# Four-bank rotation for the expert matmuls, earlier gating, and a re-ordered load and store schedule in the ViT tower

A Trainium2 kernel in raw Bass, reviewed for correctness before it was run.

## The reference

~~~python
import numpy as np
import jax
import jax.numpy as jnp
def _softmax(x, axis=-1):
    return jax.nn.softmax(x, axis=axis)
def _gelu(x):
    return jax.nn.gelu(x, approximate=True)
def _silu(x):
    return jax.nn.silu(x)
def _sigmoid(x):
    return jax.nn.sigmoid(x)
def _layernorm(x, axis=-1, eps=1e-05):
    m = jnp.mean(x, axis=axis, keepdims=True)
    v = jnp.var(x, axis=axis, keepdims=True)
    return (x - m) / jnp.sqrt(v + eps)
def _scatter_add(tgt, idx, src, axis=0):
    return tgt.at[idx].add(src)
def _segment_sum(src, seg, n):
    return jax.ops.segment_sum(src, seg, n)
kernel_name = 'mk_vit_tower_d1_tok_img512_r4_c966cf'
def setup_inputs(seed: int=0):
    np.random.seed(seed)
    _w = jnp.asarray
    def _rec_inputs():
        import jax
        import jax.numpy as jnp
        _rk = jax.random.key(seed)
        x = -0.000147625 + 0.999875 * jax.random.normal(jax.random.fold_in(_rk, 1), (64, 3, 224, 224), jnp.float32)
        return x
    x = _rec_inputs()
    def _L0_tok_setup():
        import jax, jax.numpy as jnp
        import numpy as np
        N_PATCHES = 8
        PATCH = 28
        C = 3
        IN_D = C * PATCH * PATCH
        HID = 128
        SEQ = N_PATCHES * N_PATCHES + 1
        def _positional_embedding(seq_len, dim):
            i = np.arange(seq_len)[:, None].astype(np.float32)
            j = np.arange(dim)[None, :].astype(np.float32)
            ang = i / np.power(100000.0, j / dim)
            pe = np.where(j % 2 == 0, np.sin(ang), np.cos(ang))
            return jnp.asarray(pe, dtype=jnp.float32)
        key = jax.random.key(seed)
        k1, k2, k3, k4 = jax.random.split(key, 4)
        B = 64
        X = jax.random.normal(k1, (B, C, 224, 224), dtype=jnp.float32)
        bound = 1.0 / np.sqrt(IN_D)
        W = jax.random.uniform(k2, (HID, IN_D), minval=-bound, maxval=bound, dtype=jnp.float32)
        b = jax.random.uniform(k3, (HID,), minval=-bound, maxval=bound, dtype=jnp.float32)
        class_token = jax.random.uniform(k4, (1, HID), dtype=jnp.float32)
        pos_embed = _positional_embedding(SEQ, HID)
        return {'X': X, 'W': W, 'b': b, 'class_token': class_token, 'pos_embed': pos_embed}
    _L0_tok_all = _L0_tok_setup()
    _L0_tok_in = {k: v for k, v in _L0_tok_all.items() if k in ('W', 'b', 'class_token', 'pos_embed')}
    del _L0_tok_all
    def _L0_attn_setup():
        import jax, jax.numpy as jnp
        import numpy as np
        D_MODEL = 128
        N_HEADS = 8
        D_HEAD = D_MODEL // N_HEADS
        EPS = 1e-06
        def _split_heads(t, B, S):
            return t.reshape(B, S, N_HEADS, D_HEAD).transpose(0, 2, 1, 3)
        def _reference_tuple_inner(x, Wq, bq, Wk, bk, Wv, bv, Wo, bo):
            B, S, _ = x.shape
            q = _split_heads(x @ Wq.T + bq, B, S)
            k = _split_heads(x @ Wk.T + bk, B, S)
            v = _split_heads(x @ Wv.T + bv, B, S)
            q = jax.nn.relu(q)
            k = jax.nn.relu(k)
            k_sum = k.sum(axis=-1, keepdims=True)
            attn = jnp.einsum('bhnd,bhmd->bhnm', q, k) / (k_sum + EPS)
            attn = jax.nn.softmax(attn, axis=-1)
            out = jnp.einsum('bhnm,bhmd->bhnd', attn, v)
            out = out.transpose(0, 2, 1, 3).reshape(B, S, D_MODEL)
            return (out @ Wo.T + bo, attn)
        key = jax.random.key(seed)
        ks = jax.random.split(key, 9)
        B, S = (2, 512)
        scale = 0.02
        x = jax.random.normal(ks[0], (B, S, D_MODEL), dtype=jnp.float32)
        Wq = jax.random.normal(ks[1], (D_MODEL, D_MODEL), dtype=jnp.float32) * scale
        Wk = jax.random.normal(ks[2], (D_MODEL, D_MODEL), dtype=jnp.float32) * scale
        Wv = jax.random.normal(ks[3], (D_MODEL, D_MODEL), dtype=jnp.float32) * scale
        Wo = jax.random.normal(ks[4], (D_MODEL, D_MODEL), dtype=jnp.float32) * scale
        bq = jax.random.normal(ks[5], (D_MODEL,), dtype=jnp.float32) * scale
        bk = jax.random.normal(ks[6], (D_MODEL,), dtype=jnp.float32) * scale
        bv = jax.random.normal(ks[7], (D_MODEL,), dtype=jnp.float32) * scale
        bo = jax.random.normal(ks[8], (D_MODEL,), dtype=jnp.float32) * scale
        return {'x': x, 'Wq': Wq, 'bq': bq, 'Wk': Wk, 'bk': bk, 'Wv': Wv, 'bv': bv, 'Wo': Wo, 'bo': bo}
    _L0_attn_all = _L0_attn_setup()
    _L0_attn_in = {k: v for k, v in _L0_attn_all.items() if k in ('Wq', 'bq', 'Wk', 'bk', 'Wv', 'bv', 'Wo', 'bo')}
    del _L0_attn_all
    def _L0_ffn_setup():
        import jax, jax.numpy as jnp
        import numpy as np
        B, T, C = (8, 256, 128)
        H = 256
        G, EG = (2, 4)
        E = G * EG
        K = 2
        LN_EPS = 1e-05
        def _swiglu(x):
            a, b = jnp.split(x, 2, axis=-1)
            return jax.nn.silu(a) * b
        key = jax.random.key(seed)
        ks = jax.random.split(key, 8)
        n = lambda k, shape, s: jax.random.normal(k, shape, dtype=jnp.float32) * s
        return {'x': n(ks[0], (B, T, C), 1.0), 'ln_scale': jnp.ones((C,), jnp.float32), 'ln_bias': jnp.zeros((C,), jnp.float32), 'shared_in_w': n(ks[1], (2 * H, C), 0.02), 'shared_out_w': n(ks[2], (C, H), 0.02), 'shared_out_b': jnp.zeros((C,), jnp.float32), 'expert_in_w': n(ks[3], (2 * H, C), 0.02), 'expert_out_weight': n(ks[4], (E, C, H), 0.02), 'expert_out_bias': jnp.zeros((E, C), jnp.float32), 'group_gate_w': n(ks[5], (G, C), 0.02), 'expert_gate_w': n(ks[6], (E, C), 0.02), 'group_bias': jnp.zeros((G,), jnp.float32), 'expert_bias': jnp.zeros((E,), jnp.float32)}
    _L0_ffn_all = _L0_ffn_setup()
    _L0_ffn_in = {k: v for k, v in _L0_ffn_all.items() if k in ('ln_scale', 'ln_bias', 'shared_in_w', 'shared_out_w', 'shared_out_b', 'expert_in_w', 'expert_out_weight', 'expert_out_bias', 'group_gate_w', 'expert_gate_w', 'group_bias', 'expert_bias')}
    del _L0_ffn_all
    return {'x': x, 'L0_tok_W': _L0_tok_in['W'], 'L0_tok_b': _L0_tok_in['b'], 'L0_tok_class_token': _L0_tok_in['class_token'], 'L0_tok_pos_embed': _L0_tok_in['pos_embed'], 'L0_attn_Wq': _L0_attn_in['Wq'], 'L0_attn_bq': _L0_attn_in['bq'], 'L0_attn_Wk': _L0_attn_in['Wk'], 'L0_attn_bk': _L0_attn_in['bk'], 'L0_attn_Wv': _L0_attn_in['Wv'], 'L0_attn_bv': _L0_attn_in['bv'], 'L0_attn_Wo': _L0_attn_in['Wo'], 'L0_attn_bo': _L0_attn_in['bo'], 'L0_ffn_ln_scale': _L0_ffn_in['ln_scale'], 'L0_ffn_ln_bias': _L0_ffn_in['ln_bias'], 'L0_ffn_shared_in_w': _L0_ffn_in['shared_in_w'], 'L0_ffn_shared_out_w': _L0_ffn_in['shared_out_w'], 'L0_ffn_shared_out_b': _L0_ffn_in['shared_out_b'], 'L0_ffn_expert_in_w': _L0_ffn_in['expert_in_w'], 'L0_ffn_expert_out_weight': _L0_ffn_in['expert_out_weight'], 'L0_ffn_expert_out_bias': _L0_ffn_in['expert_out_bias'], 'L0_ffn_group_gate_w': _L0_ffn_in['group_gate_w'], 'L0_ffn_expert_gate_w': _L0_ffn_in['expert_gate_w'], 'L0_ffn_group_bias': _L0_ffn_in['group_bias'], 'L0_ffn_expert_bias': _L0_ffn_in['expert_bias']}
def reference(x, L0_tok_W, L0_tok_b, L0_tok_class_token, L0_tok_pos_embed, L0_attn_Wq, L0_attn_bq, L0_attn_Wk, L0_attn_bk, L0_attn_Wv, L0_attn_bv, L0_attn_Wo, L0_attn_bo, L0_ffn_ln_scale, L0_ffn_ln_bias, L0_ffn_shared_in_w, L0_ffn_shared_out_w, L0_ffn_shared_out_b, L0_ffn_expert_in_w, L0_ffn_expert_out_weight, L0_ffn_expert_out_bias, L0_ffn_group_gate_w, L0_ffn_expert_gate_w, L0_ffn_group_bias, L0_ffn_expert_bias):
    import jax
    import jax.numpy as jnp
    def _L0_tok_ref(X, W, b, class_token, pos_embed):
        import jax, jax.numpy as jnp
        import numpy as np
        N_PATCHES = 8
        PATCH = 28
        C = 3
        IN_D = C * PATCH * PATCH
        HID = 128
        SEQ = N_PATCHES * N_PATCHES + 1
        def _positional_embedding(seq_len, dim):
            i = np.arange(seq_len)[:, None].astype(np.float32)
            j = np.arange(dim)[None, :].astype(np.float32)
            ang = i / np.power(100000.0, j / dim)
            pe = np.where(j % 2 == 0, np.sin(ang), np.cos(ang))
            return jnp.asarray(pe, dtype=jnp.float32)
        B = X.shape[0]
        patches = X.reshape(B, C, N_PATCHES, PATCH, N_PATCHES, PATCH)
        patches = patches.transpose(0, 2, 4, 1, 3, 5).reshape(B, N_PATCHES * N_PATCHES, IN_D)
        tokens = jnp.einsum('bpi,hi->bph', patches, W) + b
        cls = jnp.broadcast_to(class_token[None, :, :], (B, 1, HID))
        tokens = jnp.concatenate([cls, tokens], axis=1)
        return tokens * pos_embed[None, :, :]
    def _L0_attn_ref(x, Wq, bq, Wk, bk, Wv, bv, Wo, bo):
        import jax, jax.numpy as jnp
        import numpy as np
        D_MODEL = 128
        N_HEADS = 8
        D_HEAD = D_MODEL // N_HEADS
        EPS = 1e-06
        def _split_heads(t, B, S):
            return t.reshape(B, S, N_HEADS, D_HEAD).transpose(0, 2, 1, 3)
        def _reference_tuple_inner(x, Wq, bq, Wk, bk, Wv, bv, Wo, bo):
            B, S, _ = x.shape
            q = _split_heads(x @ Wq.T + bq, B, S)
            k = _split_heads(x @ Wk.T + bk, B, S)
            v = _split_heads(x @ Wv.T + bv, B, S)
            q = jax.nn.relu(q)
            k = jax.nn.relu(k)
            k_sum = k.sum(axis=-1, keepdims=True)
            attn = jnp.einsum('bhnd,bhmd->bhnm', q, k) / (k_sum + EPS)
            attn = jax.nn.softmax(attn, axis=-1)
            out = jnp.einsum('bhnm,bhmd->bhnd', attn, v)
            out = out.transpose(0, 2, 1, 3).reshape(B, S, D_MODEL)
            return (out @ Wo.T + bo, attn)
        return _reference_tuple_inner(x, Wq, bq, Wk, bk, Wv, bv, Wo, bo)[0]
    def _L0_ffn_ref(x, ln_scale, ln_bias, shared_in_w, shared_out_w, shared_out_b, expert_in_w, expert_out_weight, expert_out_bias, group_gate_w, expert_gate_w, group_bias, expert_bias):
        import jax, jax.numpy as jnp
        import numpy as np
        B, T, C = (8, 256, 128)
        H = 256
        G, EG = (2, 4)
        E = G * EG
        K = 2
        LN_EPS = 1e-05
        def _swiglu(x):
            a, b = jnp.split(x, 2, axis=-1)
            return jax.nn.silu(a) * b
        Bx, Tx, Cx = x.shape
        S = Bx * Tx
        flat = x.reshape(S, Cx)
        mu = flat.mean(-1, keepdims=True)
        var = ((flat - mu) ** 2).mean(-1, keepdims=True)
        flat = (flat - mu) * jax.lax.rsqrt(var + LN_EPS) * ln_scale + ln_bias
        h_shared = _swiglu(flat @ shared_in_w.T)
        out_shared = h_shared @ shared_out_w.T + shared_out_b
        g_logits = flat @ group_gate_w.T + group_bias
        g_idx = jnp.argmax(g_logits, axis=-1)
        e_logits = (flat @ expert_gate_w.T).reshape(S, G, EG)
        e_sel = jnp.take_along_axis(e_logits, g_idx[:, None, None], axis=1)[:, 0, :]
        e_sel = e_sel + expert_bias.reshape(G, EG)[g_idx]
        e_probs = jax.nn.softmax(e_sel, axis=-1)
        topv, topi = jax.lax.top_k(e_probs, K)
        topv = topv / (topv.sum(-1, keepdims=True) + 1e-08)
        disp = g_idx[:, None] * EG + topi
        h_expert = _swiglu(flat @ expert_in_w.T)
        rows = jnp.arange(S)[:, None]
        comb = jnp.zeros((S, E), flat.dtype).at[rows, disp].add(topv)
        cnt = jnp.zeros((S, E), flat.dtype).at[rows, disp].add(1.0)
        routed = cnt @ expert_out_bias
        for e in range(E):
            routed = routed + comb[:, e:e + 1] * (h_expert @ expert_out_weight[e].T)
        return (out_shared + routed).reshape(Bx, Tx, Cx)
    h = _L0_tok_ref(x, L0_tok_W, L0_tok_b, L0_tok_class_token, L0_tok_pos_embed)
    h = h + _L0_attn_ref(_layernorm(h, axis=-1), L0_attn_Wq, L0_attn_bq, L0_attn_Wk, L0_attn_bk, L0_attn_Wv, L0_attn_bv, L0_attn_Wo, L0_attn_bo)
    h = h + _L0_ffn_ref(_layernorm(h, axis=-1), L0_ffn_ln_scale, L0_ffn_ln_bias, L0_ffn_shared_in_w, L0_ffn_shared_out_w, L0_ffn_shared_out_b, L0_ffn_expert_in_w, L0_ffn_expert_out_weight, L0_ffn_expert_out_bias, L0_ffn_group_gate_w, L0_ffn_expert_gate_w, L0_ffn_group_bias, L0_ffn_expert_bias)
    return h
_drawn_inputs = setup_inputs
def setup_inputs(seed=0):
    import zlib
    import numpy as np
    out = dict(_drawn_inputs(seed))
    spreads = {'L0_ffn_ln_scale': (1.0, 0.2),
     'L0_ffn_ln_bias': (0.0, 0.1),
     'L0_ffn_shared_out_b': (0.0, 0.1),
     'L0_ffn_expert_out_bias': (0.0, 0.1),
     'L0_ffn_group_bias': (0.0, 0.1),
     'L0_ffn_expert_bias': (0.0, 0.1)}
    factors = {'L0_attn_Wq': 4.228,
     'L0_attn_bq': 7.216,
     'L0_attn_Wk': 3.932,
     'L0_attn_bk': 25.755,
     'L0_ffn_shared_in_w': 2.724,
     'L0_ffn_shared_out_w': 2.737,
     'L0_ffn_expert_in_w': 3.761,
     'L0_ffn_expert_out_weight': 3.749}
    for name, (base, spread) in spreads.items():
        noise = np.random.default_rng([zlib.crc32(name.encode()), seed]).standard_normal(out[name].shape)
        drawn = base * np.exp(spread * noise) if base else spread * noise
        out[name] = jnp.asarray(drawn.astype(out[name].dtype))
    for name, factor in factors.items():
        out[name] = (out[name] * factor).astype(out[name].dtype)
    return out
~~~

## The kernel before

This version passed the check below.

Parts that the change does not touch are left out, as marked.

~~~python
from contextlib import ExitStack
import numpy as np
import concourse.bass as bass
from concourse import mybir
F32 = mybir.dt.float32
F32R = mybir.dt.float32r
ALU = mybir.AluOpType
ACT = mybir.ActivationFunctionType
AX = mybir.AxisListType
IMAGES, CHANNELS, SIDE, GRID = 64, 3, 224, 8
PATCH = SIDE // GRID
NPATCH = GRID * GRID
SEQ = NPATCH + 1
D = 128
IN_D = CHANNELS * PATCH * PATCH
NMAIN = IN_D // 128
NTAIL = IN_D - NMAIN * 128
GROUP_IMAGES = 8
GROUPS = IMAGES // GROUP_IMAGES
TOK = GROUP_IMAGES * NPATCH
TILES = TOK // 128
HEADS, DH = 8, 16
HP = HEADS // 2
H = 256
HC = H // 128
EXPERTS, EG = 8, 4
NGATE = 2 + EXPERTS
ATTN_EPS = 1e-6
LN_EPS = 1e-5
AHEAD = 6
PIECES = [(j, j + 3) for j in range(0, NMAIN, 3)]
C_ID, C_PAR, C_TRI, C_THR, C_HROW, C_HMASK, C_PMASK = 0, 128, 130, 146, 150, 158, 286
C_B2, C_HEAD = 302, 304
NCONST = 312
# ... lines 35 to 48 left out
class Event:
    def __init__(self, ctx, nc, name, per=1):
        self.sem = ctx.enter_context(nc.semaphore(name))
# ... lines 52 to 57 left out
def vit_tower(nc, A, out):
    ctx = ExitStack()
    with ctx:
        def sb(name, shape, dt=F32):
            return ctx.enter_context(nc.sbuf_tensor(name, shape, dt))
        def ps(name, shape):
            return ctx.enter_context(nc.psum_tensor(name, shape, F32))
# ... lines 65 to 186 left out
        acc = ps("acc", [128, 512])
        scores = ps("scores", [128, 2, 512])
        B0 = ps("B0", [128, 512])
        B1 = ps("B1", [128, 512])
        O = ps("O", [128, 512])
        C0 = ps("C0", [128, 512])
        C1 = ps("C1", [128, 512])
        w_piece = [ev(f"w_piece{i}", 0) for i in range(len(PIECES))]
        w_first, w_row, w_ffn = ev("w_first", 0), ev("w_row", 0), ev("w_ffn", 0)
        x_in = [ev(f"x_in{i}", 16) for i in range(len(PIECES) + 1)]
        x_used = ev("x_used", len(PIECES))
# ... lines 198 to 207 left out
        v_full, v_done = ev("v_full"), ev("v_done", 2)
        s_full, max_done, sub_done = ev("s_full", TILES), ev("max_done", TILES), ev("sub_done", TILES)
        exp_done, psum_done = ev("exp_done", 2 * TILES), ev("psum_done", TILES)
        sum_done, rec_done = ev("sum_done", 2), ev("rec_done", 2)
# ... lines 212 to 226 left out
        silu_done, hid_done = ev("silu_done", 4), ev("hid_done", 4)
        sh_full, ysh_done = ev("sh_full"), ev("ysh_done")
        e_full, prod_done = ev("e_full", 2 * TILES), ev("prod_done", 2 * TILES)
        tree1_done, tree2_done, tree_done = ev("tree1_done", TILES), ev("tree2_done", TILES), ev("tree_done", TILES)
        yout_done = ev("yout_done")
# ... lines 232 to 235 left out
        POOL_INIT = 4
        first_loads = [(w_patch_tail[:, :], A["w_patch_tail"]), (tok_b[:, :], A["tok_b"]), (pos_t[:, :], A["pos_t"]),
                       (const[:, :], A["const"])]
        row_loads = [(cls_row, A["cls_row"].to_broadcast([128, D])), (pos0_row, A["pos0_row"].to_broadcast([128, D])),
# ... lines 240 to 243 left out
                     (ln_scale[:, :], A["ln_scale"]), (ln_bias[:, :], A["ln_bias"])]
        ffn_loads = [(w_in_raw[0][:, :], A["w_in"][:, 0]), (w_in_raw[1][:, :], A["w_in"][:, 1]),
                     (w_eout_raw[0][:, :, :], A["w_eout"][:, 0].rearrange("p (a e) d -> p a (e d)", e=EG)),
                     (w_eout_raw[1][:, :, :], A["w_eout"][:, 1].rearrange("p (a e) d -> p a (e d)", e=EG)),
# ... lines 248 to 252 left out
        FIRST, ROW, FFN = 16 * len(first_loads), 16 * len(row_loads), 16 * len(ffn_loads)
        def groups(engine, body):
            body(0, 0)
            body(1, 1)
            with engine.Fori(2, GROUPS - 3, 2) as g:
                body(g, 0)
                body(g + 1, 1)
            body(GROUPS - 2, 0)
            body(GROUPS - 1, 1)
        def has_next(g):
            return not (isinstance(g, int) and g == GROUPS - 1)
        def has_last(g):
            return not (isinstance(g, int) and g == 0)
        def out_rows(g, b2):
            rows = out.rearrange("(g t b) n d -> g b n t d", t=TILES, b=2)
            return rows[bass.ds(g, 1), b2, 1:SEQ, :, :].rearrange("g n t d -> (g n) t d")
        def prob_bank(p):
            return (B0, B1, B0, B0)[p]
        def ffn_banks(k):
            return (C0, C1) if k % 2 == 0 else (scores[:, 0, :], scores[:, 1, :])
        block = ctx.enter_context(nc.Block())
        @block.sync
        def _(sp):
            def load_x(g):
                for i, (a, b) in enumerate(PIECES):
                    need(sp, x_used, g - 1, i + 1)
                    src = A["x_main"][bass.ds(g, 1), :, a:b, :].rearrange("g p j t -> (g p) j t")
                    sp.dma_start(x_main[:, a:b, :], src).then_inc(x_in[i].sem, 16)
                need(sp, acc_full, g - 1)
                src = A["x_tail"][bass.ds(g, 1), :, :].rearrange("g p t -> (g p) t")
                sp.dma_start(x_tail[:, :], src).then_inc(x_in[-1].sem, 16)
            def store(g):
                need(sp, yout_done, g)
                for b2 in range(2):
                    sp.dma_start(out_rows(g, b2), y_out[64 * b2:64 * b2 + 64, :].rearrange("n (t d) -> n t d", d=D))\
                        .then_inc(stored.sem, 16)
            load_x(0)
            def body(g, par):
                if has_next(g):
                    load_x(g + 1)
                if has_last(g):
                    store(g - 1)
                else:
                    for dst, src in ffn_loads:
                        sp.dma_start(dst, src).then_inc(w_ffn.sem, 16)
            groups(sp, body)
            store(GROUPS - 1)
            need(sp, yout_done, GROUPS)
            sp.dma_start(out[:, 0, :], y_out[0:IMAGES, 0:D]).then_inc(stored.sem, 16)
            sp.wait_ge(stored.sem, 32 * GROUPS + 16)
        @block.tensor
        def _(pe):
            mm = nc.tensor.matmul
            def transposes(dst, tiles, rows=128):
                for t, src in enumerate(tiles):
                    last = nc.tensor.transpose(dst[0:rows, t * 128:(t + 1) * 128], src, ident)
                return last
            def patch(g, j0, j1):
                if j0 == 0:
                    need(pe, hT_done, g - 1)
                for j in range(j0, j1):
                    for i, (a, _) in enumerate(PIECES):
                        if j == a:
                            need(pe, x_in[i], g)
                            if isinstance(g, int) and g == 0:
                                pe.wait_ge(w_piece[i].sem, 16)
                    if j < NMAIN:
                        last = mm(acc[:, :], w_patch[:, j, :], x_main[:, j, :], start=(j == 0), stop=False)
                        if any(j == b - 1 for _, b in PIECES):
                            last.then_inc(x_used.sem, 1)
                    else:
                        need(pe, x_in[-1], g)
                        mm(acc[:, :], w_patch_tail[:, :], x_tail[:, :], start=False, stop=True)\
# ... lines 326 to 334 left out
            def k_proj(g):
                need(pe, hnt_done, g)
                need(pe, zt_done, g - 1)
                mm(B1[:, :], wk[:, :], hn_t[:, :], start=True, stop=True).then_inc(k_full.sem, 1)
            def q_proj(g):
                need(pe, h2_done, g - 1)
                for t in range(TILES):
# ... lines 342 to 358 left out
            def score(g, p):
                if p == 0:
                    need(pe, q_done, g)
                    if has_last(g):
                        need(pe, hid_done, g - 1)
                else:
                    need(pe, sub_done, g, p)
                for b2 in range(2):
                    b = 2 * p + b2
                    last = mm(scores[:, b2, 0:HP * SEQ], q_mask[:, b, :, :].rearrange("p e n -> p (e n)"),
                              k_bd[:, b, :, :].rearrange("p h m -> p (h m)"), start=True, stop=True)
                last.then_inc(s_full.sem, 1)
            def prob_transpose(g, p):
                need(pe, exp_done, g, 2 * p + 2)
                dst = prob_bank(p)
                if p == 0:
                    need(pe, v_done, g)
                elif p == 1:
                    need(pe, q_done, g)
                else:
                    need(pe, pt_done, g, (1, 3)[p - 2])
                transposes(dst, [probs[p % 2][:, hp, :] for hp in range(HP)]).then_inc(pt_full.sem, 1)
            def prob_v(g, p):
                need(pe, pt_done, g, p + 1)
                if p == 0:
                    need(pe, v_done, g)
                    need(pe, cscore_done, g)
                elif p == 2:
                    need(pe, o1_done, g, 2)
                for hp in range(HP):
# ... lines 389 to 392 left out
            def attn_transpose(g):
                need(pe, attn_done, g)
                need(pe, pt_done, g, 2)
                if has_last(g):
                    need(pe, cnt_done, g - 1)
                transposes(B1, [attn_nat[:, t].rearrange("p h e d -> p (h e d)") for t in range(TILES)])\
                    .then_inc(ot_full.sem, 1)
            def out_proj(g):
                need(pe, ot_done, g)
                need(pe, pt_done, g)
                if has_next(g):
                    need(pe, nat_done, g + 1)
                for t in range(TILES):
# ... lines 406 to 408 left out
            def z_transpose(g):
                need(pe, z_done, g)
                if has_next(g):
                    need(pe, hnt_done, g + 1)
                transposes(B1, [z_nat[:, t * 128:(t + 1) * 128] for t in range(TILES)]).then_inc(zt_full.sem, 1)
            def gates(g, tiles, rows):
                need(pe, zt_done, g)
                need(pe, prod_done, g - 1)
                for t in range(tiles):
                    last = mm(C0[0:rows, t * NGATE:(t + 1) * NGATE], z_t[:, t * 128:t * 128 + rows], w_gate[:, :],
                              start=True, stop=True)
                last.then_inc(g_full.sem, 1)
            def ffn_in(g, k, n):
                net, c = k // 2, k % 2
                a_bank, b_bank = ffn_banks(k)
                if k == 0:
                    need(pe, route_step, g, 2)
                    need(pe, prod_done, g - 1)
                elif k == 1 and isinstance(g, int) and g == GROUPS:
                    need(pe, hid_done, g - 1)
                elif k == 1:
                    need(pe, sub_done, g)
                else:
                    need(pe, hid_done, g, k - 1)
                need(pe, zlo_done, g)
# ... lines 434 to 439 left out
            def counts(g, tiles, rows):
                need(pe, count_done, g)
                if isinstance(g, int) and g >= GROUPS - 1:
                    need(pe, zt_done, g)
                else:
                    need(pe, pt_done, g + 1, 2)
                for t in range(tiles):
                    last = nc.tensor.transpose(B1[0:EXPERTS + 1, t * 128:t * 128 + rows], count[0:rows, t, :],
                                               ident[0:rows, 0:rows])
                last.then_inc(cnt_full.sem, 1)
            def shared_out(g, t, rows, final):
                if t == 0:
                    need(pe, hid_done, g)
                    need(pe, cnt_done, g)
                cols = slice(t * 128, t * 128 + rows)
                dst = C0[0:rows, t * D:(t + 1) * D]
                for c in range(HC):
                    mm(dst, hidden[:, c, cols], w_sout[:, c, :], start=(c == 0), stop=False)
                last = mm(dst, count_t[:, cols], out_bias[:, :], start=False, stop=True)
                if final:
                    last.then_inc(sh_full.sem, 1)
            def expert(g, u, rows):
                t, half = u // 2, u % 2
                if u == 1:
                    need(pe, ysh_done, g)
                elif u >= 2:
                    need(pe, prod_done, g, u - 1)
                if u == 0:
                    need(pe, hlo_done, g)
                dst = (C1, C0)[half]
                cols = slice(t * 128, t * 128 + rows)
                for c in range(HC):
                    w_hi, w_lo = (w[:, c, half * EG:(half + 1) * EG, :].rearrange("p e d -> p (e d)")
                                  for w in (w_eout_hi, w_eout_lo))
                    h_hi, h_lo = hidden_hi[:, c, cols], hidden_lo[:, c, cols]
                    mm(dst[0:rows, :], h_hi, w_hi, start=(c == 0), stop=False)
                    mm(dst[0:rows, :], h_hi, w_lo, start=False, stop=False)
                    last = mm(dst[0:rows, :], h_lo, w_hi, start=False, stop=(c == HC - 1))
                last.then_inc(e_full.sem, 1)
            patch(0, 0, 9)
            pe.wait_ge(w_first.sem, FIRST)
            pe.wait_ge(w_row.sem, ROW)
            pe.wait_ge(hcls_step.sem, 4)
            nc.tensor.transpose(B1[:, 0:128], hn_cls[:, :], ident).then_inc(cpe.sem, 1)
            patch(0, 9, 11)
            pe.wait_ge(cact.sem, 1)
            mm(O[:, 0:128], hn_cls_t[:, :], wq[:, :], start=True, stop=True)
            mm(O[:, 128:256], hn_cls_t[:, :], wk[:, :], start=True, stop=True)
            mm(O[:, 256:384], hn_cls_t[:, :], wv[:, :], start=True, stop=True)
            mm(O[:, 384:512], bv_col[:, 0:1].to_broadcast([128, 128]), wo[:, :], start=True, stop=True)\
                .then_inc(cpe.sem, 1)
            patch(0, 11, 15)
            pe.wait_ge(cdve.sem, 9)
            nc.tensor.transpose(C0[:, 0:128], k_cls[:, :], ident)
            nc.tensor.transpose(C0[:, 128:256], qn_cls[:, :], ident).then_inc(cpe.sem, 1)
            patch(0, 15, NMAIN + 1)
            to_natural(0)
            patch(1, 0, AHEAD)
            normed_t(0)
            def body(g, par):
                nxt, last = has_next(g), has_last(g)
                ahead = 0 if last else AHEAD
                def fill(j0, j1):
                    if nxt and j1 > ahead:
                        patch(g + 1, max(j0, ahead), j1)
                k_proj(g)
                q_proj(g)
                if last:
                    gates(g - 1, TILES, 128)
                k_sums(g)
                v_proj(g)
                if last:
                    if isinstance(g, int) and g == 1:
                        pe.wait_ge(wlo_done.sem, 4)
                    ffn_in(g - 1, 0, TOK)
                    ffn_in(g - 1, 1, TOK)
                q_transpose(g)
                if last:
                    ffn_in(g - 1, 2, TOK)
                    ffn_in(g - 1, 3, TOK)
                fill(0, 1)
                score(g, 0)
                fill(1, 3)
                score(g, 1)
                fill(3, 5)
                prob_transpose(g, 0)
                fill(5, 6)
                prob_v(g, 0)
# ... lines 528 to 540 left out
                prob_transpose(g, 3)
                if last:
                    shared_out(g - 1, 0, 128, False)
                    shared_out(g - 1, 1, 128, False)
                prob_v(g, 3)
                fill(17, NMAIN + 1)
                if last:
                    shared_out(g - 1, 2, 128, False)
                    shared_out(g - 1, 3, 128, True)
                    expert(g - 1, 0, 128)
                attn_transpose(g)
                if nxt:
                    to_natural(g + 1)
                if last:
                    expert(g - 1, 1, 128)
                out_proj(g)
                if last:
                    expert(g - 1, 2, 128)
                if nxt:
                    normed_t(g + 1)
                if last:
                    expert(g - 1, 3, 128)
                    expert(g - 1, 4, 128)
                z_transpose(g)
                if last:
                    expert(g - 1, 5, 128)
                    expert(g - 1, 6, 128)
                    expert(g - 1, 7, 128)
            pe.wait_ge(cdve.sem, 19)
            groups(pe, body)
            L = GROUPS - 1
            gates(L, TILES, 128)
            need(pe, cscore_done, L)
            for half in range(2):
                last = nc.tensor.transpose(O[:, half * 128:(half + 1) * 128],
                                           cls_scores[:, half * 128:(half + 1) * 128], ident)
            last.then_inc(tpe.sem, 1)
            ffn_in(L, 0, TOK)
            ffn_in(L, 1, TOK)
            ffn_in(L, 2, TOK)
            ffn_in(L, 3, TOK)
            pe.wait_ge(tdve.sem, 11)
            for half in range(2):
                last = nc.tensor.transpose(B0[:, half * 128:(half + 1) * 128],
# ... lines 585 to 589 left out
            for u in range(6):
                expert(L, u, 128)
            pe.wait_ge(tdve.sem, 14)
            pe.wait_ge(tpool.sem, 1)
# ... lines 594 to 598 left out
            last.then_inc(tpe.sem, 1)
            expert(L, 6, 128)
            pe.wait_ge(tact.sem, 4)
            mm(B0[0:IMAGES, 0:D], tc_attn_t[:, :], wo[:, :], start=True, stop=True).then_inc(tpe.sem, 1)
            expert(L, 7, 128)
            need(pe, z_done, GROUPS, 1)
            nc.tensor.transpose(B1[:, 0:IMAGES], z_nat[0:IMAGES, 0:128], ident[0:IMAGES, 0:IMAGES])\
# ... lines 606 to 610 left out
            shared_out(GROUPS, 0, IMAGES, True)
            expert(GROUPS, 0, IMAGES)
            expert(GROUPS, 1, IMAGES)
        @block.scalar
        def _(act):
            def go(dst, src, func=ACT.Copy, **kw):
                return nc.scalar.activation(dst, src, func, **kw)
            def natural(g, par):
                need(act, nat_full, g)
                need(act, h2_done, g - 2)
                go(h_nat[par][:, :], B0[:, :]).then_inc(nat_done.sem, 1)
            def normed_t(g):
                need(act, hnt_full, g)
# ... lines 624 to 645 left out
            def exps(g, p):
                need(act, sub_done, g, p + 1)
                need(act, pt_full, *((g, p - 1) if p >= 2 else (g - 1, p + 3)))
                need(act, psum_done, *((g, p - 1) if p >= 2 else (g - 1, p + 3)))
                need(act, pcls_done, g - 1, p // 2 + 1)
                go(probs[p % 2][:, :, :].rearrange("p h (b m) -> p h b m", b=2),
# ... lines 652 to 662 left out
            def z_out(g, n):
                need(act, zt_full, g)
                need(act, inb_full, g - 1)
                for dst in (z_hi, z_t):
                    go(dst[:, 0:n], B1[:, 0:n], ACT.Identity, scale=ln_scale[:, 0:1], bias=ln_bias[:, 0:1])\
                        .then_inc(zt_done.sem, 1)
            def hidden_high(g, c, n):
                need(act, hid_done, g, HC + c + 1)
                go(hidden_hi[:, c, 0:n], silu[c][:, 0:n]).then_inc(hhi_done.sem, 1)
            def route_exp(g, tiles, rows):
                need(act, shift_done, g)
                go(e_exp[0:rows, 0:2 * tiles, :], e_shift[0:rows, 0:2 * tiles, :], ACT.Exp).then_inc(rexp_done.sem, 1)
            def silus(g, k, n):
                need(act, ina_full, g, k + 1)
                if k >= 2:
                    need(act, hid_done, g, k - 1)
                else:
                    need(act, hlo_done, g - 1, k + 1)
                go(silu[k % 2][:, 0:n], ffn_banks(k)[0][:, 0:n], ACT.Silu).then_inc(silu_done.sem, 1)
            def counts_out(g, n):
                need(act, cnt_full, g)
                go(count_t[:, 0:n], B1[0:EXPERTS + 1, 0:n]).then_inc(cnt_done.sem, 1)
            for i, (a, b) in enumerate(PIECES):
                act.dma_start(w_patch[:, a:b, :], A["w_patch"][:, a:b, :]).then_inc(w_piece[i].sem, 16)
                if i == 0:
                    for dst, src in first_loads:
                        act.dma_start(dst, src).then_inc(w_first.sem, 16)
                elif i == 1:
                    for dst, src in row_loads:
                        act.dma_start(dst, src).then_inc(w_row.sem, 16)
            act.wait_ge(cpe.sem, 1)
            go(hn_cls_t[:, :], B1[:, 0:128]).then_inc(cact.sem, 1)
            act.wait_ge(cpe.sem, 3)
            go(k_cls_t[:, :], C0[:, 0:1]).then_inc(cact.sem, 1)
            go(qn_cls_t[:, :], C0[:, 128:129]).then_inc(cact.sem, 1)
            act.wait_ge(pool_init.sem, POOL_INIT)
            act.wait_ge(cact.sem, 3)
            for hp in range(HP):
                r = slice(32 * hp, 32 * hp + 32)
                go(k_bd[r, :, hp, NPATCH:SEQ], k_cls_t[r, 0:1].unsqueeze(2).to_broadcast([32, GROUP_IMAGES, 1]))\
                    .then_inc(cact.sem, 1)
            natural(0, 0)
            normed_t(0)
            def body(g, par):
                nxt, last = has_next(g), has_last(g)
                k_plain(g)
                k_blocks(g)
# ... lines 710 to 722 left out
                if last:
                    hidden_high(g - 1, 1, TOK)
                    route_exp(g - 1, TILES, 128)
                else:
                    act.wait_ge(w_ffn.sem, FFN)
                    for i in range(2):
                        go(w_in_hi[:, i], w_in_raw[i][:, :]).then_inc(whi_done.sem, 1)
# ... lines 730 to 737 left out
                if nxt:
                    natural(g + 1, 1 - par)
                    normed_t(g + 1)
                z_out(g, TOK)
                if not last:
                    for c in range(HC):
                        go(w_eout_hi[:, c].rearrange("p e d -> p (e d)"), w_eout_raw[c].rearrange("p a b -> p (a b)"))\
                            .then_inc(whi_done.sem, 1)
            groups(act, body)
            L = GROUPS - 1
            route_exp(L, TILES, 128)
# ... lines 749 to 768 left out
        def _(dve):
            v = nc.vector
            def bcast(ap, n):
                return ap.unsqueeze(len(ap.shape)).to_broadcast(list(ap.shape) + [n])
            def moments(src, stats, m, var, scale, offset, bn_done, step, var_done, g, tiles, rows):
                r, T = slice(0, rows), slice(0, tiles)
                for t in range(tiles):
                    v.bn_stats(stats[r, t, :], src[r, t * 128:(t + 1) * 128]).then_inc(bn_done.sem, 1)
                need(dve, bn_done, g, tiles)
                v.tensor_tensor(m[r, 1, T], stats[r, T, 1], stats[r, T, 4], ALU.add).then_inc(step.sem, 1)
# ... lines 779 to 787 left out
                v.tensor_scalar(var[r, T], m[r, 5, T], scale / D, offset, ALU.mult, ALU.add).then_inc(var_done.sem, 1)
            def normalise(dst, src, mv, rstd, done, tiles, rows):
                for t in range(tiles):
                    v.tensor_scalar(dst[0:rows, t * 128:(t + 1) * 128], src[0:rows, t * 128:(t + 1) * 128],
                                    mv[0:rows, 0, t:t + 1], rstd[0:rows, t:t + 1], ALU.subtract, ALU.mult)\
                        .then_inc(done.sem, 1)
            def tokens(g):
                need(dve, acc_full, g)
                v.scalar_tensor_tensor(h_t[:, :].rearrange("p (b n) -> p b n", n=NPATCH),
                                       acc[:, :].rearrange("p (b n) -> p b n", n=NPATCH), tok_b[:, 0:1],
                                       pos_t[:, :].unsqueeze(1).to_broadcast([128, GROUP_IMAGES, NPATCH]),
                                       ALU.add, ALU.mult).then_inc(hT_done.sem, 1)
            def norm1(g, par):
                need(dve, nat_done, g)
                moments(h_nat[par], stats1, mv1, var1, 1.0, LN_EPS, bn1_done, mv1_step, var1_done, g, TILES, 128)
                need(dve, rstd1_done, g)
                normalise(hn_nat, h_nat[par], mv1, rstd1, hn_done, TILES, 128)
            def q_add(g):
                need(dve, q_full, g)
                need(dve, qt_full, g - 1)
# ... lines 808 to 825 left out
            def row_maxes(g, p):
# ... lines 827 to 831 left out
                v.tensor_tensor(shift[p % 2][:, :, :, :], s, bcast(row_max[p % 2][:, :, :], SEQ), ALU.subtract)\
                    .then_inc(sub_done.sem, 1)
            def row_sums(g, p):
                need(dve, exp_done, g, 2 * p + 2)
# ... lines 836 to 856 left out
            def attn_sum(g, half):
# ... lines 858 to 861 left out
                cls = attn_cls[half][:, :, :, :, :].rearrange("p a h b d -> p (a h) b d")
                dst = attn_nat[:, 2 * half:2 * half + 2].rearrange("p a h e d -> p (a h) e d")
                for b2 in range(2):
                    for e in range(2):
                        o, r = slice(64 * b2, 64 * b2 + 64), slice(64 * e, 64 * e + 64)
                        v.tensor_tensor(dst[o, :, e, :], attn_patch[half][r, :, b2, :], cls[r, :, b2, :], ALU.add)\
                            .then_inc(attn_done.sem, 1)
            def residual(g, par):
                need(dve, y_full, g)
                need(dve, hbo_done, g)
                v.tensor_tensor(h2[par][:, :], B0[:, :], h_nat[par][:, :], ALU.add).then_inc(h2_done.sem, 1)
            def norm2(g, src, tiles, rows):
                need(dve, h2_done, g)
                moments(src, stats2, mv2, var2, 1.0 + LN_EPS, LN_EPS * LN_EPS, bn2_done, mv2_step, var2_done, g, tiles,
                        rows)
                need(dve, rstd2_done, g)
                normalise(z_nat, src, mv2, rstd2, z_done, tiles, rows)
            def logits(g, tiles, rows):
                r, T, S = slice(0, rows), tiles, 2 * tiles
                gates_ps = C0[r, 0:T * NGATE].rearrange("p (t n) -> p t n", n=NGATE)
                gb = gate_b[r, :].unsqueeze(1).to_broadcast([rows, T, NGATE])
                need(dve, g_full, g)
# ... lines 884 to 938 left out
            def hidden_mul(g, k, n):
                net, c = k // 2, k % 2
                need(dve, silu_done, g, k + 1)
                need(dve, inb_full, g, k + 1)
                dst = silu[c] if net else hidden[:, c]
                v.tensor_tensor(dst[:, 0:n], silu[k % 2][:, 0:n], ffn_banks(k)[1][:, 0:n], ALU.mult)\
                    .then_inc(hid_done.sem, 1)
            def shared_add(g, src, tiles, rows):
                need(dve, sh_full, g)
                need(dve, stored, g - 1)
                v.tensor_tensor(y_out[0:rows, 0:tiles * D], C0[0:rows, 0:tiles * D], src[0:rows, 0:tiles * D], ALU.add)\
                    .then_inc(ysh_done.sem, 1)
            def weigh(g, u, rows):
                t, half = u // 2, u % 2
                need(dve, e_full, g, u + 1)
                if u == 0:
                    need(dve, comb_done, g)
                if half == 0:
                    if t >= 2:
                        need(dve, tree_done, g, t - 1)
                    else:
                        need(dve, tree_done, g - 1, t + 3)
                src = (C1, C0)[half]
                v.tensor_tensor(prod[t % 2][0:rows, half, :].rearrange("p (e d) -> p e d", d=D),
                                src[0:rows, :].rearrange("p (e d) -> p e d", d=D),
                                bcast(comb[0:rows, t, half * EG:(half + 1) * EG], D), ALU.mult).then_inc(prod_done.sem, 1)
            def output(g, tiles, rows):
                need(dve, ysh_done, g)
                need(dve, tree_done, g, tiles)
                v.tensor_tensor(y_out[0:rows, 0:tiles * D], y_out[0:rows, 0:tiles * D],
                                routed[0:rows, 0:tiles].rearrange("p t d -> p (t d)"), ALU.add).then_inc(yout_done.sem, 1)
            dve.wait_ge(w_first.sem, FIRST)
            dve.wait_ge(w_row.sem, ROW)
            v.tensor_tensor(h_cls[:, :], cls_row[:, :], pos0_row[:, :], ALU.mult).then_inc(hcls_step.sem, 1)
            v.tensor_copy(k_sel[:, 0:HEADS], const[:, C_HEAD:C_HEAD + HEADS]).then_inc(cdve.sem, 1)
            dve.wait_ge(hcls_step.sem, 1)
            v.bn_stats(cls_stats[:, :], h_cls[:, :]).then_inc(hcls_step.sem, 1)
            dve.wait_ge(hcls_step.sem, 2)
            v.bn_aggr(cls_mv[:, :], cls_stats[:, :]).then_inc(hcls_step.sem, 1)
            dve.wait_ge(cpow_step.sem, 2)
            dve.wait_ge(hcls_step.sem, 3)
# ... lines 980 to 1005 left out
            v.tensor_tensor(cc_mul[:, :], qn_cls[:, :], k_cls[:, :], ALU.mult).then_inc(cdve.sem, 1)
            v.tensor_tensor(v_cls_rows[:, :], v_cls[:, :], const[:, C_HMASK:C_HMASK + 128], ALU.mult)\
                .then_inc(cdve.sem, 1)
            v.tensor_tensor(h_cls_bo[:, :], h_cls[:, :], bo2[:, :], ALU.add).then_inc(cdve.sem, 1)
            dve.wait_ge(cdve.sem, 16)
            v.tensor_reduce(cc_row[:, :], cc_mul[:, :].rearrange("p (h d) -> p h d", d=DH), AX.X, ALU.add)\
                .then_inc(cdve.sem, 1)
            dve.wait_ge(cdve.sem, 17)
            v.tensor_tensor(cc_pick[:, :], cc_row[:, :], const[:, C_HROW:C_HROW + 8], ALU.mult).then_inc(cdve.sem, 1)
            dve.wait_ge(cdve.sem, 18)
            dve.wait_ge(cact.sem, 3)
            v.tensor_scalar(k_sel[:, HEADS:16], const[:, C_HEAD:C_HEAD + HEADS], qn_cls_t[:, 0:1], None, ALU.mult)\
                .then_inc(cdve.sem, 1)
            v.tensor_reduce(cc_col[:, :], cc_pick[:, :], AX.X, ALU.add).then_inc(cdve.sem, 1)
            tokens(0)
            norm1(0, 0)
            def body(g, par):
                nxt, last = has_next(g), has_last(g)
                q_add(g)
                if last:
                    logits(g - 1, TILES, 128)
                q_norm(g)
                if last and has_last(g - 1):
                    output(g - 2, TILES, 128)
                if last:
                    hidden_mul(g - 1, 0, TOK)
                    hidden_mul(g - 1, 1, TOK)
                    hidden_mul(g - 1, 2, TOK)
                    hidden_mul(g - 1, 3, TOK)
                row_maxes(g, 0)
                row_maxes(g, 1)
                row_sums(g, 0)
                if last:
                    choose(g - 1, TILES, 128)
                row_maxes(g, 2)
                row_sums(g, 1)
                attn_scale(g, 0)
                row_maxes(g, 3)
                if last:
                    weights(g - 1, TILES, 128)
# ... lines 1046 to 1052 left out
                if last:
                    shared_add(g - 1, h2[1 - par], TILES, 128)
                    weigh(g - 1, 0, 128)
                if nxt:
                    norm1(g + 1, 1 - par)
                if last:
                    weigh(g - 1, 1, 128)
                residual(g, par)
                if last:
                    weigh(g - 1, 2, 128)
                norm2(g, h2[par], TILES, 128)
                if last:
                    for u in range(3, 2 * TILES):
                        weigh(g - 1, u, 128)
            groups(dve, body)
            L = GROUPS - 1
            output(L - 1, TILES, 128)
# ... lines 1070 to 1130 left out
        def _(pool):
# ... lines 1132 to 1135 left out
            def norm_scale2(g, tiles, rows):
                need(pool, var2_done, g)
                q.tensor_tensor(rstd2[0:rows, 0:tiles], var2[0:rows, 0:tiles], neg_half[0:rows, 0:tiles], ALU.pow)\
                    .then_inc(rstd2_done.sem, 1)
            def bias_residual(g, par):
                need(pool, nat_done, g)
                need(pool, hn_done, g)
                q.tensor_tensor(h_nat[par][:, :].rearrange("p (t d) -> p t d", d=D),
                                h_nat[par][:, :].rearrange("p (t d) -> p t d", d=D),
                                bo2[:, :].unsqueeze(1).to_broadcast([128, TILES, D]), ALU.add).then_inc(hbo_done.sem, 1)
# ... lines 1146 to 1199 left out
            pool.wait_ge(cdve.sem, 16)
            def body(g, par):
                nxt, last = has_next(g), has_last(g)
                if last:
# ... lines 1204 to 1221 left out
            L = GROUPS - 1
# ... lines 1223 to 1240 left out
OUT_SHAPE = (IMAGES, SEQ, D)
def kernel(x, L0_tok_W, L0_tok_b, L0_tok_class_token, L0_tok_pos_embed, L0_attn_Wq, L0_attn_bq, L0_attn_Wk,
# ... lines 1243 to 1280 left out
    for name, a in layouts.items():
        a = np.ascontiguousarray(a)
        arrays[f"in_{name}"] = a
        A[name] = nc.dram_tensor(f"in_{name}", a.shape, mybir.dt.from_np(a.dtype), kind="ExternalInput").ap()
    out = nc.dram_tensor("out_tokens", OUT_SHAPE, F32, kind="ExternalOutput").ap()
# ... lines 1286 to 1289 left out
~~~

## The change

The expert output matmuls rotate over four PSUM banks (C1, the two scores banks, C0) instead of two, so TensorE can run up to three units ahead of the VectorE weighting. Gate matmuls and routing logits move to the front of each group's body so that the FFN can start earlier. The SP queue loads the first four image groups before its first store and then pairs `store(g - 4)` with `load_x(g)`. At start-up the small constants are loaded after the first patch weight pieces, and more patch matmuls run before the class-token chain.

~~~diff
--- before.py
+++ after.py
@@ -269,8 +269,10 @@
         def prob_bank(p):
             return (B0, B1, B0, B0)[p]
         def ffn_banks(k):
             return (C0, C1) if k % 2 == 0 else (scores[:, 0, :], scores[:, 1, :])
+        def expert_bank(u):
+            return (C1, scores[:, 0, :], scores[:, 1, :], C0)[u % 4]
         block = ctx.enter_context(nc.Block())
         @block.sync
         def _(sp):
             def load_x(g):
@@ -286,18 +288,18 @@
                 for b2 in range(2):
                     sp.dma_start(out_rows(g, b2), y_out[64 * b2:64 * b2 + 64, :].rearrange("n (t d) -> n t d", d=D))\
                         .then_inc(stored.sem, 16)
             load_x(0)
-            def body(g, par):
-                if has_next(g):
-                    load_x(g + 1)
-                if has_last(g):
-                    store(g - 1)
-                else:
-                    for dst, src in ffn_loads:
-                        sp.dma_start(dst, src).then_inc(w_ffn.sem, 16)
-            groups(sp, body)
-            store(GROUPS - 1)
+            load_x(1)
+            for dst, src in ffn_loads:
+                sp.dma_start(dst, src).then_inc(w_ffn.sem, 16)
+            load_x(2)
+            load_x(3)
+            with sp.Fori(4, GROUPS) as g:
+                store(g - 4)
+                load_x(g)
+            for g in range(GROUPS - 4, GROUPS):
+                store(g)
             need(sp, yout_done, GROUPS)
             sp.dma_start(out[:, 0, :], y_out[0:IMAGES, 0:D]).then_inc(stored.sem, 16)
             sp.wait_ge(stored.sem, 32 * GROUPS + 16)
         @block.tensor
@@ -459,15 +461,19 @@
                 if final:
                     last.then_inc(sh_full.sem, 1)
             def expert(g, u, rows):
                 t, half = u // 2, u % 2
-                if u == 1:
-                    need(pe, ysh_done, g)
-                elif u >= 2:
-                    need(pe, prod_done, g, u - 1)
                 if u == 0:
                     need(pe, hlo_done, g)
-                dst = (C1, C0)[half]
+                elif u == 1 and not (isinstance(g, int) and g >= GROUPS - 1):
+                    need(pe, sub_done, g + 1)
+                elif u == 3:
+                    need(pe, ysh_done, g)
+                elif u >= 4:
+                    need(pe, prod_done, g, u - 3)
+                if isinstance(g, int) and g == GROUPS:
+                    need(pe, prod_done, g - 1)
+                dst = expert_bank(u)
                 cols = slice(t * 128, t * 128 + rows)
                 for c in range(HC):
                     w_hi, w_lo = (w[:, c, half * EG:(half + 1) * EG, :].rearrange("p e d -> p (e d)")
                                   for w in (w_eout_hi, w_eout_lo))
@@ -475,25 +481,25 @@
                     mm(dst[0:rows, :], h_hi, w_hi, start=(c == 0), stop=False)
                     mm(dst[0:rows, :], h_hi, w_lo, start=False, stop=False)
                     last = mm(dst[0:rows, :], h_lo, w_hi, start=False, stop=(c == HC - 1))
                 last.then_inc(e_full.sem, 1)
-            patch(0, 0, 9)
+            patch(0, 0, 12)
             pe.wait_ge(w_first.sem, FIRST)
             pe.wait_ge(w_row.sem, ROW)
             pe.wait_ge(hcls_step.sem, 4)
             nc.tensor.transpose(B1[:, 0:128], hn_cls[:, :], ident).then_inc(cpe.sem, 1)
-            patch(0, 9, 11)
+            patch(0, 12, 14)
             pe.wait_ge(cact.sem, 1)
             mm(O[:, 0:128], hn_cls_t[:, :], wq[:, :], start=True, stop=True)
             mm(O[:, 128:256], hn_cls_t[:, :], wk[:, :], start=True, stop=True)
             mm(O[:, 256:384], hn_cls_t[:, :], wv[:, :], start=True, stop=True)
             mm(O[:, 384:512], bv_col[:, 0:1].to_broadcast([128, 128]), wo[:, :], start=True, stop=True)\
                 .then_inc(cpe.sem, 1)
-            patch(0, 11, 15)
+            patch(0, 14, 17)
             pe.wait_ge(cdve.sem, 9)
             nc.tensor.transpose(C0[:, 0:128], k_cls[:, :], ident)
             nc.tensor.transpose(C0[:, 128:256], qn_cls[:, :], ident).then_inc(cpe.sem, 1)
-            patch(0, 15, NMAIN + 1)
+            patch(0, 17, NMAIN + 1)
             to_natural(0)
             patch(1, 0, AHEAD)
             normed_t(0)
             def body(g, par):
@@ -502,11 +508,11 @@
                 def fill(j0, j1):
                     if nxt and j1 > ahead:
                         patch(g + 1, max(j0, ahead), j1)
                 k_proj(g)
+                if last:
+                    gates(g - 1, TILES, 128)
                 q_proj(g)
-                if last:
-                    gates(g - 1, TILES, 128)
                 k_sums(g)
                 v_proj(g)
                 if last:
                     if isinstance(g, int) and g == 1:
@@ -555,16 +561,17 @@
                     expert(g - 1, 1, 128)
                 out_proj(g)
                 if last:
                     expert(g - 1, 2, 128)
+                if last:
+                    expert(g - 1, 3, 128)
                 if nxt:
                     normed_t(g + 1)
                 if last:
-                    expert(g - 1, 3, 128)
                     expert(g - 1, 4, 128)
+                    expert(g - 1, 5, 128)
                 z_transpose(g)
                 if last:
-                    expert(g - 1, 5, 128)
                     expert(g - 1, 6, 128)
                     expert(g - 1, 7, 128)
             pe.wait_ge(cdve.sem, 19)
             groups(pe, body)
@@ -683,12 +690,12 @@
                 need(act, cnt_full, g)
                 go(count_t[:, 0:n], B1[0:EXPERTS + 1, 0:n]).then_inc(cnt_done.sem, 1)
             for i, (a, b) in enumerate(PIECES):
                 act.dma_start(w_patch[:, a:b, :], A["w_patch"][:, a:b, :]).then_inc(w_piece[i].sem, 16)
-                if i == 0:
+                if i == 2:
                     for dst, src in first_loads:
                         act.dma_start(dst, src).then_inc(w_first.sem, 16)
-                elif i == 1:
+                elif i == 3:
                     for dst, src in row_loads:
                         act.dma_start(dst, src).then_inc(w_row.sem, 16)
             act.wait_ge(cpe.sem, 1)
             go(hn_cls_t[:, :], B1[:, 0:128]).then_inc(cact.sem, 1)
@@ -957,9 +964,9 @@
                     if t >= 2:
                         need(dve, tree_done, g, t - 1)
                     else:
                         need(dve, tree_done, g - 1, t + 3)
-                src = (C1, C0)[half]
+                src = expert_bank(u)
                 v.tensor_tensor(prod[t % 2][0:rows, half, :].rearrange("p (e d) -> p e d", d=D),
                                 src[0:rows, :].rearrange("p (e d) -> p e d", d=D),
                                 bcast(comb[0:rows, t, half * EG:(half + 1) * EG], D), ALU.mult).then_inc(prod_done.sem, 1)
             def output(g, tiles, rows):
@@ -1020,11 +1027,11 @@
             tokens(0)
             norm1(0, 0)
             def body(g, par):
                 nxt, last = has_next(g), has_last(g)
+                if last:
+                    logits(g - 1, TILES, 128)
                 q_add(g)
-                if last:
-                    logits(g - 1, TILES, 128)
                 q_norm(g)
                 if last and has_last(g - 1):
                     output(g - 2, TILES, 128)
                 if last:
~~~

## The check

The check is the build for the chip, then a run in the instruction-level simulator with its race detector on. The run must end, and the outputs must be finite and agree with the reference within bounds. The ways it can end:

A. it passes
B. a data race: two accesses to the same memory (SBUF, PSUM or DRAM) that nothing orders, a PSUM bank conflict among them
C. a semaphore race: a wait that different increments can meet, or an increment or clear that is not ordered with a wait and can change what the wait sees
D. deadlock or hang: instructions wait on each other for ever, whether the build finds the cycle, the simulator stops, or the run times out
E. NaN or inf turns up in an output or on the way
F. wrong values: finite, but they differ from the reference by more than the check allows
G. a read of memory that was never written or still holds another tile's data, or an access out of bounds
H. the build refuses the kernel: no space, an operand or instruction that the hardware rules do not allow, or a check of the builder such as low-precision accumulation
I. the chip stops the program with an error

## The review, before the run

**Expert banks.** `expert_bank(u)` gives C1, scores0, scores1, C0 and repeats. Take body(g), with e = g-1.
- u=0 writes C1. Its last reader was `hidden_mul(e, 2)`, and `shared_out(e, 0)` waited for all of `hid_done` first.
- u=1 writes scores0. Its last readers are the four `row_maxes(g, p)`, and `need(pe, sub_done, g + 1)` becomes `sub_done` of the current group, all four counts.
- u=2 writes scores1, covered by the same wait because TensorE runs in order.
- u=3 writes C0, which `shared_add` reads. `need(pe, ysh_done, g)` moved here from u=1, which no longer uses C0.
- u=4..7 wait for `prod_done` 1..4, which are the `weigh` calls for u=0..3. These are the previous readers of the same banks.

`weigh` takes its source from the same function, so reader and writer agree. The two scores halves are 2 KiB each. The Trainium skill's PSUM page puts collisions at bank and quadrant, so reading one half while the other is written is safe.

**Next users of scores.** `score(g, 0)` waits only for `hid_done`, which says nothing of `weigh`. Earlier in the same TensorE stream, however, `gates(g-1)` and `ffn_in(g-1, 0)` wait for all eight `prod_done` of g-2. `ffn_in(…, 1)` and the score matmuls follow them, so every `weigh` read is finished.

**Tail.**
- For g = 7, u=1 skips `sub_done`. `ffn_in(L, 1)` already waited for it, and `hlo_done(L)` follows all the hidden products, so `ffn_in(L, 3)` has been consumed.
- `ffn_in(GROUPS, 1)` waits for `hid_done` and `zlo_done`, and `ffn_in(GROUPS, 0)` before it waits for `prod_done(L)`.
- `expert(GROUPS, 1)` writes scores0 after `shared_out(GROUPS, 0)` waited for `hid_done(GROUPS)`.

**Deadlock in the body.**
- VectorE order: `shared_add`, weigh 0, `norm1(g+1)`, weigh 1, `residual`, weigh 2, `norm2`, weigh 3..7.
- TensorE order: experts 0, 1, `out_proj`, 2, 3, `normed_t`, 4, 5, `z_transpose`, 6, 7.
- Expert 5 needs weigh 1, which precedes `residual`. `z_transpose` needs `norm2`, hence weigh 2 and expert 2, already issued. Expert 7 needs weigh 3, which needs only expert 3. There is no cycle.

**Gates and logits first.** `gates(g-1)` needs `zt_done(g-1)`, which `k_proj(g)` awaits anyway, and `prod_done(g-2)`, which VectorE signals in the previous body. `logits` needs `g_full`, and TensorE reaches it without `q_add`. C0 and the q projection bank look disjoint, since `q_proj` waits for `h2_done`, the reader of B0.

**SP schedule.**
- `load_x(g)` needs patch(g-1), which runs in body(g-2). `store(g-4)` needs `output(g-4)`, also in body(g-2).
- `shared_add(1)` in body 2 needs store 0, which sits behind `load_x(3)`. That load needs patch(2), finished in body 1.
- `load_x(4)` follows store 0 and is needed only in body 3. The later trips repeat this with g = 5..7.
- Stores 0..3 run in the loop and 4..7 after it, so `stored` ends at 32·8+16 as awaited.
- Each x piece still waits for `x_used` of the previous group, so no two loads of one piece share a semaphore in flight.
- The FFN weights keep their place after `load_x(1)`.

**Start-up.** `patch(0, 0, 12)` needs only pieces 0..3 and their weights. The splits 12, 14, 17, 19 cover every j once. The tail weights are used after the `w_first` wait. `first_loads` and `row_loads` are each still issued once, so FIRST and ROW hold.

**Shapes and numerics.** The scores slices are already used as two-dimensional operands in `ffn_banks`. The order of accumulation within an expert is unchanged.

**Least trusted.** Two things cannot be closed from the text shown. The first is whether `sp.Fori(4, GROUPS)` has an exclusive end and a default step of 1. The old `Fori(2, GROUPS - 3, 2)` gives 2 and 4 under either reading of the end, and an inclusive end would load a ninth group. The second is that the omitted class-token matmuls in the tail must not use the scores banks; the visible ones use O, B0 and B1.

A 0.78, B 0.07, C 0.01, D 0.05, E 0.01, F 0.02, G 0.03, H 0.03, I 0.00

Forecast: A

## The result

The version passed the check.

## Which parts matter

Each of these was run through the same check:

- the change without its part at lines 463 to 479 (from `if u == 1:`) of the kernel before: gave wrong values ("output 0 (64, 65, 128): relative error 7.852e-01 (under 2e-2 is asked for); farthest at (31, 23, 1): 11.622962951660156 for 0.2106531858444214")
- the change without its part at lines 484 to 491 (from `patch(0, 9, 11)`) of the kernel before: failed with a data race ("RaceCondition: Single-core race (core 0) / READ(x_main) without proper synchronization with prior op WRITE(x_main) that updates x_in3 to 32, but this READ only waited on x_in3 >= 16. The prior op is SDMA packets on HWDGE queue of SP (qSPDynamicHW) engines 0,1,2,3,4,5,6,7,8,9,10,11,12,13,14,15 (#10 on engine 0). / Prior Instruction I-66 :  SP DMACopy wait:S[x_used]>=4 out=[dt.float32@x_main_set+4608:[[9216, 128], [1, 1536]]] in=[dt.float32@in_x_main_set+1184256:[[9216, 128], [1, 1536]]] queue=qSPDynamicHW mode=Copy oob_is_err=True cce_op=AluOpType.bypass ")

## Why

**Writer and reader of an expert bank.** TensorE uses `dst = expert_bank(u)` and VectorE uses `src = expert_bank(u)`, so each `weigh` reads the bank its matmul filled. The run without lines 463 to 479 put TensorE back on `(C1, C0)[half]` and left VectorE on the rotation. Then u=1 is written to C0 and read from scores 0, u=2 is written to C1 and read from scores 1, and u=0 and u=3 agree among the first four. That run gave wrong values, with relative error 7.852e-01.

That part also contains the change of `patch(0, 0, 9)` to `patch(0, 0, 12)`. Without it, `patch(0, 12, 14)` follows `patch(0, 0, 9)`, so j = 9, 10, 11 of group 0 are never accumulated. Two faults are therefore mixed in the one run. The farthest error is in image 31, which is group 3 with eight images per group. The skipped j of group 0 do not reach that image, so the bank mismatch explains that point. How the total error divides between the two is not settled.

**Start-up split.** The calls cover 0–12, 12–14, 14–17 and 17–19, each j once. The run without lines 484 to 491 kept `patch(0, 0, 12)` but restored `patch(0, 9, 11)` and `patch(0, 11, 15)`. The j = 11 matmul of the first call is the fourth increment of `x_used`. SP's load of piece 3 for group 1 waits for exactly that (`S[x_used]>=4`) and writes offset 4608 = 9·512 of `x_main`. The repeated j = 9 waits only for `x_in3 >= 16`, which group 0 already gave, while that load raises it to 32. The race message names these numbers. A piece is released by its last matmul and may not be read again.

**Reuse of the scores banks inside a body.** Expert 1 waits `need(pe, sub_done, g + 1)`, all four subtractions of the current group, so VectorE has finished with both banks; expert 2 follows in order. Experts 4 to 7 wait `need(pe, prod_done, g, u - 3)`, the read four units earlier in the same bank. An offset of `u - 2` would ask for one read more than needed and cost overlap; `u - 4` would let a matmul overwrite a bank before its read. Not run.

**Next group's use of scores.** `score` does not wait for `prod_done`. `gates(g - 1, …)` and `ffn_in(g - 1, 0, TOK)` come earlier on TensorE and carry `need(pe, prod_done, g - 1)`, which in this call means all eight products of the group before. That orders `ffn_in(g - 1, 1, TOK)` and the scores after every read of the rotated banks. Whether VectorE's own order, in which `logits` and `hidden_mul` of the next body follow the weighting, would suffice without both waits is not settled. Not run.

**C0.** The wait `need(pe, ysh_done, g)` moved from u=1 to u=3, because u=3 is now the first expert to write C0 after `shared_out`. Left at u=1 it would also be safe, only later. Dropped, expert 3 could overwrite what `shared_add` reads. Not run.

**SP order.** `store(g - 4)` and `load_x(g)` both depend on work done by the end of body g-2. The store that `shared_add(1)` needs sits behind `load_x(3)`, which needs only patch(2) from body 1. There is no cycle. The passing run agrees with `sp.Fori(4, GROUPS)` covering 4 to 7, but no printed text states its end rule.

No run isolates the moved gates and logits, the new SP loop or the moved constant loads.

## On a chip

The pass leaves open real timing and PSUM collisions on silicon. The Trainium skill's PSUM page says that two engines on one bank and quadrant at once raise an error even when they touch disjoint columns. The code keeps TensorE and VectorE apart in the rotated banks through semaphore waits and the order within each engine, and no chip run is shown.

## The review in hindsight

The forecast was right. Two steps that the later runs bear on were in the review: "`weigh` takes its source from the same function, so reader and writer agree", and "The splits 12, 14, 17, 19 cover every j once." Each run with a part left out breaks at least one of these two statements, and each failed.

The step that decided the reuse question was finding the order between the weighting and the next scores. The review noted that `score(g, 0)` "waits only for `hid_done`, which says nothing of `weigh`", and then closed it with the `prod_done` waits in `gates` and `ffn_in` earlier in the TensorE stream. No run isolates that step. The quoted words are too strong: `score(g, 0)` also waits for `q_done`, and `hidden_mul(g - 1, …)` comes after `weigh(g - 2, …)` in VectorE's stream.

The doubt about `sp.Fori(4, GROUPS)` was a fair one to leave open. The pass fits an exclusive end and a step of 1, which the text alone did not show.

One small gap: the review said each x piece waits for `x_used`, but did not say that the release comes with the last matmul of the piece. That makes the start-up splits a matter of safety as well as of coverage, as the race in the second run showed.

## What to carry to other kernels

When a rotation of PSUM banks is changed, check that producer and consumer take the bank from the same expression; the run in which only one side rotated finished and gave wrong values. When a loop over pieces is cut at new points, check that the cuts cover each index exactly once, since a repeat can read a buffer whose release has already been signalled. When a left-out part spans two edits, separate their effects, for instance by where the error lies, before crediting either.
